# First layer norm split between ScalarE and VectorE, with the second placement stage re-ordered and the segment-row gathers paced by their own completions

A Trainium2 kernel in raw Bass, reviewed for correctness before it was run.

## The reference

~~~python
import numpy as np
import jax
import jax.numpy as jnp
def _softmax(x, axis=-1):
    return jax.nn.softmax(x, axis=axis)
def _gelu(x):
    return jax.nn.gelu(x, approximate=True)
def _silu(x):
    return jax.nn.silu(x)
def _sigmoid(x):
    return jax.nn.sigmoid(x)
def _layernorm(x, axis=-1, eps=1e-05):
    m = jnp.mean(x, axis=axis, keepdims=True)
    v = jnp.var(x, axis=axis, keepdims=True)
    return (x - m) / jnp.sqrt(v + eps)
def _scatter_add(tgt, idx, src, axis=0):
    return tgt.at[idx].add(src)
def _segment_sum(src, seg, n):
    return jax.ops.segment_sum(src, seg, n)
kernel_name = 'mk_gnn_resnorm_d2_gnn_r8_28f723'
def setup_inputs(seed: int=0):
    np.random.seed(seed)
    _w = jnp.asarray
    def _rec_inputs():
        import jax
        import jax.numpy as jnp
        _gk = jax.random.key(seed)
        x = -0.000202 + 1 * jax.random.normal(jax.random.fold_in(_gk, 1), (6250, 128), jnp.float32)
        src = jax.random.randint(jax.random.fold_in(_gk, 2), (100000,), 0, 6250, jnp.int32)
        dst = jnp.minimum((6250 * jax.random.uniform(jax.random.fold_in(_gk, 3), (100000,)) ** 2.0).astype(jnp.int32), 49999)
        _o = jnp.argsort(dst, stable=True)
        src = src[_o]
        dst = dst[_o]
        edge_weight = jax.random.uniform(jax.random.fold_in(_gk, 12), (100000,), jnp.float32, 0.0, 0.999999)
        return (x, src, dst, edge_weight)
    x, src, dst, edge_weight = _rec_inputs()
    def _L0_gnn_setup():
        import jax, jax.numpy as jnp
        import numpy as np
        N_NODES = 6250
        N_EDGES = 100000
        D_IN = 128
        U = 128
        H = 128
        key = jax.random.key(seed)
        ks = jax.random.split(key, 8)
        s = lambda d: 1.0 / np.sqrt(d)
        x = jax.random.normal(ks[0], (N_NODES, D_IN), dtype=jnp.float32)
        edge_index = jax.random.randint(ks[1], (2, N_EDGES), 0, N_NODES, dtype=jnp.int64)
        W1 = jax.random.normal(ks[2], (D_IN, U), dtype=jnp.float32) * s(D_IN)
        b1 = jax.random.normal(ks[3], (U,), dtype=jnp.float32) * 0.01
        W2 = jax.random.normal(ks[4], (2 * U, H), dtype=jnp.float32) * s(2 * U)
        b2 = jax.random.normal(ks[5], (H,), dtype=jnp.float32) * 0.01
        W3 = jax.random.normal(ks[6], (H, H), dtype=jnp.float32) * s(H)
        b3 = jax.random.normal(ks[7], (H,), dtype=jnp.float32) * 0.01
        return {'x': x, 'edge_index': edge_index, 'W1': W1, 'b1': b1, 'W2': W2, 'b2': b2, 'W3': W3, 'b3': b3}
    _L0_gnn_all = _L0_gnn_setup()
    _L0_gnn_in = {k: v for k, v in _L0_gnn_all.items() if k in ('W1', 'b1', 'W2', 'b2', 'W3', 'b3')}
    del _L0_gnn_all
    def _L1_gnn_setup():
        import jax, jax.numpy as jnp
        import numpy as np
        N_NODES = 12500
        N_EDGES = 200000
        D_IN = 128
        D_OUT = 128
        key = jax.random.key(seed)
        k1, k2, k3, k4 = jax.random.split(key, 4)
        X = jax.random.normal(k1, (N_NODES, D_IN), dtype=jnp.float32)
        edge_index = jax.random.randint(k2, (2, N_EDGES), 0, N_NODES, dtype=jnp.int32)
        edge_values = jax.random.uniform(k3, (N_EDGES,), dtype=jnp.float32)
        W = jax.random.normal(k4, (D_OUT, D_IN), dtype=jnp.float32) * 0.01
        b = jnp.zeros((D_OUT,), dtype=jnp.float32)
        return {'X': X, 'edge_index': edge_index, 'edge_values': edge_values, 'W': W, 'b': b}
    _L1_gnn_all = _L1_gnn_setup()
    _L1_gnn_in = {k: v for k, v in _L1_gnn_all.items() if k in ('W', 'b')}
    del _L1_gnn_all
    return {'x': x, 'src': src, 'dst': dst, 'edge_weight': edge_weight, 'L0_gnn_W1': _L0_gnn_in['W1'], 'L0_gnn_b1': _L0_gnn_in['b1'], 'L0_gnn_W2': _L0_gnn_in['W2'], 'L0_gnn_b2': _L0_gnn_in['b2'], 'L0_gnn_W3': _L0_gnn_in['W3'], 'L0_gnn_b3': _L0_gnn_in['b3'], 'L1_gnn_W': _L1_gnn_in['W'], 'L1_gnn_b': _L1_gnn_in['b']}
def reference(x, src, dst, edge_weight, L0_gnn_W1, L0_gnn_b1, L0_gnn_W2, L0_gnn_b2, L0_gnn_W3, L0_gnn_b3, L1_gnn_W, L1_gnn_b):
    import jax
    import jax.numpy as jnp
    def _L0_gnn_ref(x, edge_index, W1, b1, W2, b2, W3, b3):
        import jax, jax.numpy as jnp
        import numpy as np
        N_NODES = 6250
        N_EDGES = 100000
        D_IN = 128
        U = 128
        H = 128
        h = x @ W1 + b1
        src = edge_index[0]
        dst = edge_index[1]
        h_i = h[dst]
        h_j = h[src]
        e = jnp.concatenate([h_i, h_j - h_i], axis=-1)
        m = jax.nn.relu(e @ W2 + b2)
        m = jax.nn.relu(m @ W3 + b3)
        out = jax.ops.segment_max(m, dst, num_segments=N_NODES)
        return jax.nn.relu(out)
    def _L1_gnn_ref(X, edge_index, edge_values, W, b):
        import jax, jax.numpy as jnp
        import numpy as np
        N_NODES = 12500
        N_EDGES = 200000
        D_IN = 128
        D_OUT = 128
        dst = edge_index[0]
        src = edge_index[1]
        msgs = edge_values[:, None] * X[src]
        AX = jax.ops.segment_sum(msgs, dst, num_segments=X.shape[0])
        return jnp.einsum('nd,od->no', AX, W) + b
    edge_index = jnp.stack([src, dst])
    x = _layernorm(x + _L0_gnn_ref(x, edge_index, L0_gnn_W1, L0_gnn_b1, L0_gnn_W2, L0_gnn_b2, L0_gnn_W3, L0_gnn_b3), axis=-1)
    x = _layernorm(x + _L1_gnn_ref(x, edge_index, edge_weight, L1_gnn_W, L1_gnn_b), axis=-1)
    return x
_drawn_inputs = setup_inputs
def setup_inputs(seed=0):
    import zlib
    import numpy as np
    out = dict(_drawn_inputs(seed))
    spreads = {'L1_gnn_b': (0.0, 0.1)}
    factors = {'L0_gnn_b1': 8.0, 'L0_gnn_b2': 8.0, 'L0_gnn_b3': 5.819}
    for name, (base, spread) in spreads.items():
        noise = np.random.default_rng([zlib.crc32(name.encode()), seed]).standard_normal(out[name].shape)
        drawn = base * np.exp(spread * noise) if base else spread * noise
        out[name] = jnp.asarray(drawn.astype(out[name].dtype))
    for name, factor in factors.items():
        out[name] = (out[name] * factor).astype(out[name].dtype)
    return out
~~~

## The kernel before

This version passed the check below.

Parts that the change does not touch are left out, as marked.

~~~python
import concourse.bass as bass
from concourse import mybir
from contextlib import ExitStack
P = 128
D = 128
N = 6250
E = 100000
H = -(-N // P)
NP = P * H
HX = -(-H // 4) * 4
GT = 4
GE = GT * P
TA = 2 * GT
PA = 98
T = PA * TA
EP = T * P
G = T // GT
UN = 4
IT = G // UN
RING = 3 * UN
RB = 6
AHEAD = 4
LATE = 2
BEHIND = 2
BEAT = 5
ITR = G // RING
EPA = TA * P
LASTN = N - (H - 1) * P
LASTE = E - (PA - 1) * EPA
CH = 7
CN = CH * P
NORM = [8, 8, 8, 8, 8, 6, 3]
NC = len(NORM)
XL = 16
NBK = H
SL = 3
CK = 2
FR = P
K = T // CK
GK = GT // CK
SLOTS = SL * FR
KW = D + 1
RW = 400
RD = SL * KW + 1
NF = K
NX = NBK + 1
USED = (CK * P + (SL - 1) * NBK) // SL
NPAIR = (K * USED + NBK * (P - 1)) // P
PU = 20
PL = 10
PS = 5
AHEAD = 4
RR = 3 * UN
RS = RR // GK
SLOT_STEPS = 3
SB = 4
ST = SB * GT
NV = 6
PERM_LAG = 6
PERM_STEPS = 4
RELS = 8192
ROUND = 12582912.0
THIRD = 1.0 / 3.0
NB = -(-H // GT)
LO = 64
WIDE = LO + NX
SPLIT = 4
EPS = 1e-5
WEIGHTS, CONSTS = 6, 14
assert sum(NORM) == H and SPLIT * CH % GT == 0 and H == CH * CH and G % UN == 0 and USED < FR and NF <= NPAIR and NPAIR + NX <= 4 * P and RR % (2 * GK) == 0 and G % SB == 0 and RING % SB == 0 and N < RELS and 0 < LASTE <= EPA and 0 < LASTN <= P
ALU = mybir.AluOpType
ACT = mybir.ActivationFunctionType
AX_X = mybir.AxisListType.X
# ... lines 74 to 76 left out
BF = mybir.dt.bfloat16
def gnn_kernel(nc, x, src, dst, edge_weight, W1, b1, W2, b2, W3, b3, WL, bL, out):
    ds = bass.ds
    IOA = bass.IndirectOffsetOnAxis
    with ExitStack() as ctx:
        def sb(name, shape, dt=F32):
            return ctx.enter_context(nc.sbuf_tensor(name, shape, dt))
        def psum(name, shape):
            return ctx.enter_context(nc.psum_tensor(name, shape, F32))
        def sem(name):
            return ctx.enter_context(nc.semaphore(name))
        def dram(name, shape, dt=F32):
            return nc.dram_tensor(name, shape, dt, kind="Internal").ap()
# ... lines 90 to 250 left out
        COUNT, MANY = GT * NBK, GT * NBK + GK * NBK
# ... lines 252 to 255 left out
        VALS = MANY + GK
        VG = GK * SL * NV
# ... lines 258 to 276 left out
        start_done, start_next = sem("start_done"), sem("start_next")
        full_done, full_sum = sem("full_done"), sem("full_sum")
        places_done, hot_done, placed_ps, placed = map(sem, ("places_done", "hot_done", "placed_ps", "placed"))
        row_ld = [sem(f"row_ld{s}") for s in range(RB)]
        win_ld = [sem(f"win_ld{s}") for s in range(UN)]
        p_ps, p_ev, p_st = map(sem, ("p_ps", "p_ev", "p_st"))
        blk_done, slot_ps, slot_step, slot_done, many_ev = map(sem, ("blk_done", "slot_ps", "slot_step", "slot_done", "many_ev"))
        first_done, occ_ps = sem("first_done"), sem("occ_ps")
        xw_st = sem("xw_st")
        lots_done, firsts_ps, sums_done, begin_ps, moved_done, step_ps, step_done = map(
            sem, ("lots_done", "firsts_ps", "sums_done", "begin_ps", "moved_done", "step_ps", "step_done"))
        turn_done, passed_ps, pairs_done, zero_st = map(sem, ("turn_done", "passed_ps", "pairs_done", "zero_st"))
        fat_zero = sem("fat_zero")
        far_done, act_hot = sem("far_done"), sem("act_hot")
        q_ld = [sem(f"q_ld{s}") for s in range(RING)]
        oh_done, m1_done, relu1, z_done, relu2, run_done, t_done, run_ev = map(
            sem, ("oh_done", "m1_done", "relu1", "z_done", "relu2", "run_done", "t_done", "run_ev"))
        run_st = [sem(f"run_st{s}") for s in range(UN)]
        seg_ld = [sem(f"seg_ld{k}") for k in range(NC)]
        x1_sum, var_done, std_done, rstd_done, x1_done = map(
            sem, ("x1_sum", "var_done", "std_done", "rstd_done", "x1_done"))
        res_done = sem("res_done")
        rel_ready, perm_step, perm_ready, vals_ps, vals_in = map(sem, ("rel_ready", "perm_step", "perm_ready", "vals_ps", "vals_in"))
        rel_split, rel_ps, rel_rows_done, rel_st = map(sem, ("rel_split", "rel_ps", "rel_rows_done", "rel_st"))
        xw_ps, xw_even, xw_odd = map(sem, ("xw_ps", "xw_even", "xw_odd"))
        pick_done, later_done, keys_done = map(sem, ("pick_done", "later_done", "keys_done"))
        at_ps, at_ev, fat_ps, fat_ev = map(sem, ("at_ps", "at_ev", "fat_ps", "fat_ev"))
        fat_st = [sem(f"fat_st{s}") for s in range(RS)]
        pair_ld = row_ld + win_ld
        node_hot_done, sum_ps, sum_done, out_done, out_st = map(sem, ("node_hot_done", "sum_ps", "sum_done", "out_done", "out_st"))
        def grp(i, r, n=UN):
            return n * i + r
        def i_of(i, r, n=UN):
            return n // UN * i + r // UN
        def runs(i, r, n=UN):
            return not isinstance(i, int) or 0 <= n * i + r < G
        def old(i, r, n=UN):
            return not isinstance(i, int) or n * i + r >= 0
        def turn_of(i, r):
            return RING // SB * i + r // SB
        ROWS0 = [len(range(r, G, RB)) for r in range(RB)]
        WINS0 = [len(range(r, G, UN)) for r in range(UN)]
        PAIRS0 = [16 * (ROWS0[r] + (IT if r < UN else 0)) for r in range(RB)] + [16 * (GT * WINS0[r] + GK * IT) for r in range(UN)]
        def on_act(r):
            return r % 4 != 3
        def by_act(i, r):
            return sum(map(on_act, range(PU))) * i + sum(map(on_act, range(r)))
        def batch(b):
            return range(b * GT, min(H, (b + 1) * GT))
        tiles = tab.rearrange("(f p) w -> f p w", p=P)
# ... lines 327 to 329 left out
        def _(pool):
# ... lines 331 to 342 left out
            nc.gpsimd.iota(iota_f[:], pattern=[[1, P]], base=0, channel_multiplier=0, **kw).then_inc(consts, 1)
            pool.wait_ge(consts_a, 6)
            nc.gpsimd.affine_select(out=ident[:], in_=ident[:], compare_op=ALU.not_equal, fill=1.0, base=0,
                                    pattern=[[-1, P]], channel_multiplier=1).then_inc(consts, 1)
# ... lines 347 to 356 left out
            nc.gpsimd.affine_select(out=corner[:], in_=corner[:], compare_op=ALU.not_equal, fill=1.0, base=1 - P,
                                    pattern=[[1, P]], channel_multiplier=P).then_inc(consts, 1)
            pool.wait_ge(consts, CONSTS - 1)
            nc.gpsimd.affine_select(out=diff[:], in_=ident[:], compare_op=ALU.not_equal, fill=-1.0, base=-1,
                                    pattern=[[1, P]], channel_multiplier=-1).then_inc(consts, 1)
            pool.wait_ge(wt_ld, 16 * WEIGHTS)
            nc.gpsimd.tensor_tensor(wpq[:, 0, :], w2[:, 0, :], w2[:, 1, :], ALU.subtract).then_inc(wpq_done, 1)
            nc.gpsimd.tensor_copy(wpq[:, 1, :], w2[:, 1, :]).then_inc(wpq_done, 1)
            beats = {1: (wT_ps, 2), 2: (wf_ps, 1), 8: (pq_ps, 2 * (HX // GT)), 9: (start_next, 1)}
            beats.update({k: (xT_ps, 2 * k - 1) for k in range(3, 8)})
            pool.wait_ge(dst_st, 16)
            for c in range(CH):
                k = c % len(edge_rows)
                pool.wait_ge(tile_found, c + 1)
                if c >= len(edge_rows):
                    pool.wait_ge(counted, c - len(edge_rows) + 1)
                for h in range(CH):
                    if (c * CH + h) % BEAT == 0 and (c * CH + h) // BEAT in beats:
                        pool.wait_ge(*beats[(c * CH + h) // BEAT])
                    pool.indirect_dma_start(edge_rows[k][:, h, :], None, dst_tab[:, :],
                                            IOA(ap=tile_i[:, c * CH + h:c * CH + h + 1], axis=0)).then_inc(tile_rows[k], 16)
            pool.wait_ge(q_st, 16 * (HX // GT))
            pool.wait_ge(p_ev, HX // GT)
            for g in range(G):
                if g >= AHEAD:
                    pool.wait_ge(m1_done, g - AHEAD + 1)
                for j in range(GT):
                    t = GT * g + j
                    pool.indirect_dma_start(qg[:, g % RING, j, :], None, q_tab[:, :], IOA(ap=src_ti[:, t:t + 1], axis=0)).then_inc(q_ld[g % RING], 16)
            for s in range(UN):
                pool.wait_ge(run_st[s], 16 * IT)
            pool.wait_ge(vals_ps, G)
            beats = {24: (rstd_done, 2), 28: (x1_sum, 3), 32: (rstd_done, 3), 36: (x1_sum, 4), 40: (rstd_done, 4), 44: (x1_sum, 5), 46: (rstd_done, 5)}
            for h in range(H):
                if h in beats:
                    pool.wait_ge(*beats[h])
                pool.indirect_dma_start(rows[:, h, :], None, seg_tab[:, :],
                                        IOA(ap=end_i[:, h:h + 1], axis=0)).then_inc(seg_ld[chunk_of[h]], 16)
            pool.wait_ge(fat_zero, 1)
            pool.wait_ge(zero_st, 16 * (NPAIR - NF + NX))
            for u in range(G // 2):
                if u + 1 < G // 2:
                    pool.wait_ge(fat_ps, 2 * GK * (u + 2))
                pool.wait_ge(at_ev, 2 * u + 2)
                pool.wait_ge(keys_done, 2 * u + 2)
                for k in range(2 * GK * u, 2 * GK * (u + 1)):
                    pool.wait_ge(fat_ev, k + 1)
                    pool.indirect_dma_start(tab[:, :], IOA(ap=row_at[0:FR, k:k + 1], axis=0), fat[0:FR, k % RR, :], None).then_inc(fat_st[k // GK % RS], 16)
        @block.sync
        def _(sp):
            ev = lambda a: a[0:(PA - 1) * EPA].rearrange("(p j) -> p j", j=EPA)
            tail = lambda a: a[(PA - 1) * EPA:E].rearrange("(a j) -> a j", a=1)
            cut = 96
            sp.dma_start(dst_i[0:cut, :], ev(dst)[0:cut, :]).then_inc(dst_ld, 16)
            sp.wait_ge(pads_set, 2)
            sp.dma_start(prev_i[1:PA, :], ev(dst)[:, EPA - 1:EPA], allow_slow_non_contiguous=True).then_inc(dst_ld, 16)
            sp.dma_start(dst_i[cut:PA - 1, :], ev(dst)[cut:PA - 1, :]).then_inc(dst_ld, 16)
# ... lines 414 to 462 left out
            for g in range(G + LATE):
                if g + UN < G:
                    sp.wait_ge(m1_done, g + 1)
                    sp.sem_inc(sp_waited, 1)
                    windows(p_tab, g + UN)
                if LATE <= g and g - LATE + RB < G:
                    sp.wait_ge(run_done, g - LATE + 1)
                    sp.sem_inc(sp_waited, 1)
                    rows0(g - LATE + RB)
                if g % 8 == 7 and NF + g // 8 < NPAIR:
                    sp.dma_start(tiles[NF + g // 8], zeros[:, :]).then_inc(zero_st, 16)
            sp.wait_ge(rel_rows_done, len(rel_banks))
# ... lines 475 to 495 left out
            def xw_store(b):
                sp.wait_ge((xw_even, xw_odd)[b % 2], b // 2 + 1)
                sp.dma_start(xw_tab.rearrange("(h p) d -> p h d", p=P)[:, b * GT:(b + 1) * GT, :], xw[:, b * GT:(b + 1) * GT, :]
                             ).then_inc(x_ld[b] if b < UN else xw_st, 16)
            for g in range(UN, 2 * UN):
                sp.wait_ge(pick_done, g - UN + 1)
# ... lines 502 to 536 left out
            for c, cols in enumerate(norm_cols):
                sp.wait_ge(out_done, c + 1)
                end = min(cols.stop, H - 1)
                sp.dma_start(node(out[cols.start * P:end * P, :]), acc[:, cols.start:end, :]).then_inc(out_st, 16)
            sp.dma_start(out[(H - 1) * P:N, :], acc[0:LASTN, H - 1, :]).then_inc(out_st, 16)
            sp.wait_ge(out_st, 16 * (NC + 1))
        @block.scalar
        def _(act):
# ... lines 545 to 556 left out
            def pq_copy(k):
                for a, to in enumerate((p_sb, q_sb)):
                    act.wait_ge(pq_ps, 2 * k + a + 1)
                    nc.scalar.activation(to[:, k * GT:(k + 1) * GT, :], by_block(pq_banks[k % 2][:, a, :]), ACT.Copy).then_inc(pq_sb, 1)
# ... lines 561 to 567 left out
            for k in range(2, HX // GT + 3, 2):
# ... lines 569 to 571 left out
                for a in (k - 2, k - 1):
                    if a < HX // GT:
                        pq_copy(a)
            def place(stage, b):
                _, offs = nc.values_load_multi_w_load_instructions(
                    col_off_i[0:1, b * GT:(b + 1) * GT], engines=bass.OrderedEngineSet([mybir.EngineType.Activation]), min_val=0, max_val=NP,
                    skip_runtime_bounds_check_because="a count of full nodes in the columns before is below the count of nodes")
                act.wait_ge(placed_ps, stage * NB + b + 1)
                for j, h in enumerate(batch(b)):
                    if stage * H + h > 0:
                        act.wait_ge(placed, stage * H + h)
                    nc.scalar.activation(compact_T[stage][:, ds(offs[j], P)], place_ps[b % len(place_ps)][:, j * P:(j + 1) * P],
                                         ACT.Copy).then_inc(placed, 1)
            act.wait_ge(q_st, 16 * (HX // GT))
            for b in range(NB):
                act.wait_ge(places_done, 1 + (batch(b)[0] >= SPLIT * CH))
                place(0, b)
            for b in range(HX // GT):
                act.wait_ge(p_ps, b + 1)
# ... lines 591 to 607 left out
                act.wait_ge(run_ev, grp(i, r) + 1)
                act.dma_start(seg_tab.rearrange("(g t e) d -> g e t d", e=P, t=GT)[ds(grp(i, r), 1)].rearrange("a e t d -> (a e) t d"),
                              run_e[:, r % UN, :, :]).then_inc(run_st[r % UN], 16)
            def many_copy(i, r):
                act.wait_ge(slot_done, grp(i, r) + 1)
                nc.scalar.activation(many[0:NBK, ds(GK * grp(i, r), GK)], s_ps[0:NBK, r % 2, MANY:MANY + GK], ACT.Copy).then_inc(many_ev, 1)
            def step0(i, r):
                for part, lag in ((relu_1, 2), (relu_2, 3), (run_copy, 4), (many_copy, 2), (store, 4)):
                    if runs(i, r - lag):
                        part(i, r - lag)
            for r in range(UN):
                step0(0, r)
            with act.Fori(1, IT) as i:
                for r in range(UN):
                    step0(i, r)
            for r in range(4):
                step0(IT, r)
            def roots(n, c):
                act.wait_ge(var_done, n * NC + c + 1)
                cols = norm_cols[c]
                nc.scalar.activation(std[:, cols], mv[:, cols, 1], ACT.Sqrt, bias=eps[:]).then_inc(std_done, 1)
            for c, cols in enumerate(norm_cols):
                roots(0, c)
                act.wait_ge(rstd_done, c + 1)
                for h in range(cols.start, cols.stop):
                    last = nc.scalar.activation(x1[:, h, :], x1_sums[:, h, :], ACT.Identity, bias=shift_by[:, h:h + 1], scale=rstd[:, h:h + 1])
                last.then_inc(x1_done, 1)
                for b in range(NB):
                    if chunk_of[batch(b)[-1]] + BEHIND == c:
                        place(1, b)
            for b in range(NB):
                if chunk_of[batch(b)[-1]] + BEHIND >= NC:
                    place(1, b)
            for b in range(0, HX // GT, 2):
                act.wait_ge(xw_ps, b + 1)
                nc.scalar.activation(xw[:, b * GT:(b + 1) * GT, :], by_block(place_ps[b % len(place_ps)]), ACT.Copy).then_inc(xw_even, 1)
            def row_at_ev(i, r):
                act.wait_ge(at_ps, grp(i, r, RING) + 1)
                nc.scalar.activation(row_at[0:FR, ds(GK * grp(i, r, RING), GK)], s_ps[0:FR, r % 2, 0:GK], ACT.Identity, bias=iota_p[0:FR, :]).then_inc(at_ev, 1)
            def fat_copy(i, r):
                for c in range(GK):
                    k = (GK * r + c) % RR
                    act.wait_ge(fat_ps, GK * grp(i, r, RING) + c + 1)
                    if c == 0 and old(i, r - RS, RING):
                        act.wait_ge(fat_st[r % RS], 16 * GK * (RING // RS * i + r // RS))
                    for q in range(SL):
                        last = nc.scalar.activation(fat[0:FR, k, q * KW:q * KW + D], fat_bank[r % 3][0:FR, c, q * P:(q + 1) * P], ACT.Copy,
                                                    scale=slot_cols[:, ds(2 * SL * (GK * grp(i, r, RING) + c) + 2 * q + 1, 1)])
                    last.then_inc(fat_ev, 1)
            def step1(i, r):
                row_at_ev(i, r)
                fat_copy(i, r)
            act.wait_ge(fat_zero, 1)
            for r in range(RING):
# ... lines 662 to 676 left out
            def third_hots(i, n):
                for r in range(n + 1):
                    if r < n and on_act(r):
                        key_far(i, r)
                    if r > 0 and on_act(r - 1):
                        key_hot(i, r - 1)
            third_hots(0, PU)
            with act.Fori(1, NPAIR // PU) as i:
                third_hots(i, PU)
            third_hots(NPAIR // PU, NPAIR % PU)
            for c, cols in enumerate(norm_cols):
                roots(1, c)
                act.wait_ge(rstd_done, NC + c + 1)
                for h in range(NORM[c]):
                    k = cols.start + h
                    last = nc.scalar.activation(acc[:, k, :], acc[:, k, :], ACT.Identity, bias=shift_by[:, k:k + 1], scale=rstd[:, k:k + 1])
                last.then_inc(out_done, 1)
        @block.vector
        def _(dve):
# ... lines 696 to 700 left out
            V = nc.vector
# ... lines 702 to 725 left out
            def node_partition(c):
# ... lines 727 to 730 left out
                V.scalar_tensor_tensor(node_oh[0:PA, s, 0:CN], iota_n[0:PA, :], last_c[:, c:c + 1], above[0:PA, s, 0:CN],
                                       ALU.is_le, ALU.mult).then_inc(node_oh_done, 1)
            def node_tile(c):
                cols = slice(c * CH, (c + 1) * CH)
# ... lines 735 to 739 left out
                link(V.tensor_tensor(tile_of[:, cols], tile_in[:, cols], found[:, :, TA], ALU.add))
                V.tensor_copy(tile_i[:, cols], tile_of[:, cols]).then_inc(tile_found, 1)
            for c in range(CH + 1):
                if c < CH:
# ... lines 744 to 777 left out
            def places(n, a, b, known):
                new = slice((0, SPLIT * CH + CH)[n], known)
                cols = slice(a, b)
                dve.wait_ge(counted, -(-known // CH))
                V.scalar_tensor_tensor(start[:, new], tile_of[:, new], float(P), below[:, new], ALU.mult, ALU.add).then_inc(start_done, 1)
                dve.wait_ge(start_next, n + 1)
                V.tensor_tensor(full[:, cols], end_ps[:, cols], start[:, cols], ALU.is_gt).then_inc(full_done, 1)
                V.tensor_scalar(end_i[:, cols], end_ps[:, cols], -1.0, 0.0, ALU.add, ALU.max)
                dve.wait_ge(full_sum, n + 1)
# ... lines 787 to 789 left out
                link(V.scalar_tensor_tensor(in_col[:, cols], in_col_ps[:, cols], 1.0, full[:, cols], ALU.add, ALU.mult))
                V.tensor_scalar(in_col[:, cols], in_col[:, cols], -1.0, None, ALU.add).then_inc(places_done, 1)
                dve.wait_ge(places_done, n + 1)
            def one_hots(columns):
# ... lines 794 to 824 left out
            def rows_of(i, r):
                s = r % 2
                dve.wait_ge(slot_ps, grp(i, r, RING) + 1)
                V.tensor_scalar(third[:], s_ps[:, s, COUNT:COUNT + GK * NBK], THIRD, ROUND, ALU.mult, ALU.add).then_inc(slot_step, 1)
            def firsts_of(i, r):
                step = SLOT_STEPS * grp(i, r, RING)
# ... lines 831 to 836 left out
                V.tensor_tensor_scan(first_b[:, r % 2, :, :].rearrange("p c b -> p (c b)"), keep[:, :, :].rearrange("p c b -> p (c b)"),
                                     rows3[:, :, :].rearrange("p c b -> p (c b)"), 0.0, ALU.mult, ALU.add).then_inc(first_done, 1)
            def slots_of(i, r):
                s = r % 2
                dve.wait_ge(occ_ps, grp(i, r, RING) + 1)
                V.tensor_tensor(picked[:, :, :], s_ps[:, s, 0:GT * NBK].rearrange("p (t b) -> p t b", b=NBK), blk_oh[:, s, :, :], ALU.mult).then_inc(slot_step, 1)
                dve.wait_ge(slot_step, SLOT_STEPS * grp(i, r, RING) + SLOT_STEPS)
                V.tensor_reduce(slot_t[:, ds(GT * grp(i, r, RING), GT)], picked[:, :, :], axis=AX_X, op=ALU.add).then_inc(slot_done, 1)
# ... lines 845 to 861 left out
            def slot_thirds(i, r):
                dve.wait_ge(slot_done, grp(i, r, RING) + SB)
                V.tensor_scalar(slot_third[:], batch_of_slots(i, r), -1.0, THIRD, ALU.add, ALU.mult).then_inc(perm_step, 1)
            def slot_rows(i, r):
                dve.wait_ge(perm_step, PERM_STEPS * turn_of(i, r) + 1)
                V.tensor_scalar(slot_row[:], slot_third[:], ROUND, ROUND, ALU.add, ALU.subtract).then_inc(perm_step, 1)
            def slot_columns(i, r):
                dve.wait_ge(perm_step, PERM_STEPS * turn_of(i, r) + 2)
                V.scalar_tensor_tensor(slot_q[:], slot_row[:], -float(SL), batch_of_slots(i, r), ALU.mult, ALU.add).then_inc(perm_step, 1)
            def slot_hots(i, r):
                dve.wait_ge(perm_step, PERM_STEPS * turn_of(i, r) + 3)
# ... lines 873 to 893 left out
            def scan(i, r):
# ... lines 895 to 899 left out
                if old(i, r - 1, RING):
                    dve.wait_ge(run_done, grp(i, r, RING))
                    first = run[:, 1 - s, GE - 1:GE]
                V.tensor_tensor_scan(run[:, s, :], row_bc[:, r % RB, GE:2 * GE], z_ps[:, s, :], first, ALU.mult, ALU.max).then_inc(run_done, 1)
            def step0(i, r):
                b = r - PERM_LAG
# ... lines 906 to 947 left out
            def moments(c, v):
# ... lines 949 to 951 left out
                for h in range(NORM[c]):
                    last = V.bn_aggr(mv[:, norm_cols[c].start + h, :], part[:, h, :])
                last.then_inc(var_done, 1)
            def scales(n, c):
                cols = norm_cols[c]
                dve.wait_ge(std_done, n * NC + c + 1)
                link(V.reciprocal(rstd[:, cols], std[:, cols]))
                V.scalar_tensor_tensor(shift_by[:, cols], mv[:, cols, 0], -1.0, rstd[:, cols], ALU.mult, ALU.mult).then_inc(rstd_done, 1)
            dve.wait_ge(m1_done, G)
            dve.wait_ge(t_done, G)
            dve.wait_ge(many_ev, G)
            link(V.tensor_scalar(many[:], many[:], 1.0, THIRD, ALU.add, ALU.mult))
            V.tensor_scalar(lots[:], many[:], ROUND, ROUND, ALU.add, ALU.subtract).then_inc(lots_done, 1)
            dve.wait_ge(lots_done, 1)
            one_hots(range(min(H, hot_late)))
            dve.wait_ge(firsts_ps, 1)
            V.tensor_copy(firsts[:], firsts_bank)
            link(V.tensor_scalar(moved[:], firsts_bank[0:NX], -1.0, float(FR), ALU.mult, ALU.add))
            link(V.scalar_tensor_tensor(lots[:], moved[:], is_last[0:NX, :], lots[:], ALU.mult, ALU.max))
            link(V.tensor_tensor_scan(total[:], lots[:], lots[:], 0.0, ALU.add, ALU.max))
            link(V.tensor_scalar(last_f[:], total[:, K - 1:K], float(FR - 1), None, ALU.add))
# ... lines 973 to 978 left out
            dve.wait_ge(begin_ps, 1)
            link(V.tensor_scalar(begin[:], begin_bank, float(FR), None, ALU.mult))
            V.tensor_scalar(moved[:], moved[:], begin[:, :], None, ALU.add).then_inc(moved_done, 1)
            V.tensor_tensor(turn[:], begin_bank, last_f[:], ALU.add).then_inc(turn_done, 1)
# ... lines 983 to 991 left out
            dve.wait_ge(step_ps, 1)
            link(V.tensor_scalar(step_hi[:], step_bank, 1.0 / 256.0, ROUND, ALU.mult, ALU.add))
            link(V.tensor_scalar(step_hi[:], step_hi[:], ROUND, 256.0, ALU.subtract, ALU.mult))
            V.tensor_copy(step_b[0:LO, :], step_hi[0:LO])
            V.tensor_tensor(step_b[LO:WIDE, :], step_bank[LO:WIDE], step_hi[LO:WIDE], ALU.subtract).then_inc(step_done, 1)
            dve.wait_ge(passed_ps, 1)
            V.tensor_scalar(acc_at[:], passed_bank[0:1, :], float(NBK - 1), float(P), ALU.min, ALU.mult)
            V.tensor_scalar(end_at[:], end_bank, -1.0, 0.0, ALU.add, ALU.max).then_inc(pairs_done, 1)
            for k, bank in enumerate(rel_banks):
                dve.wait_ge(rel_ps, k + 1)
                n = min(GE, -(-SL * K // P) * P - k * GE)
                V.tensor_copy(rel_rows[:, k * GE:k * GE + n], bank[:, 0:n]).then_inc(rel_rows_done, 1)
            for k in range(UN):
                dve.wait_ge(run_st[k], 16 * IT)
            one_hots(range(hot_late, H))
            for c, cols in enumerate(norm_cols):
                dve.wait_ge(seg_ld[c], 16 * NORM[c])
                for h in range(cols.start, cols.stop):
                    last = V.scalar_tensor_tensor(x1_sums[:, h, :], rows[:, h, :], full[:, h:h + 1], x_sb[:, h, :], ALU.mult, ALU.add)
                last.then_inc(x1_sum, 1)
                dve.wait_ge(x1_sum, c + 1)
                moments(c, x1_sums[:, cols, :])
                scales(0, c)
            def picks(i, r):
                s = r % UN
                dve.wait_ge(row_ld[s], 16 * (ROWS0[s] + i_of(i, r, RING) + 1))
                if old(i, r - UN, RING):
                    dve.wait_ge(fat_ps, GK * (grp(i, r - UN, RING) + 1))
                for j in range(CK):
                    last = V.tensor_scalar(pick[:, s, j, :], row_bc[:, s, 0:GK * SLOTS], node_id[:, j:j + 1], None, ALU.is_equal)
                last.then_inc(pick_done, 1)
            def later_blocks(i, r):
                s = r % UN
                if old(i, r - UN, RING):
                    dve.wait_ge(at_ps, grp(i, r - UN, RING) + 1)
                V.tensor_tensor(later[:, s, :, :], iota_f[0:WIDE, 0:FR].unsqueeze(1).to_broadcast([WIDE, GK, FR]),
                                firsts[:, ds(GK * grp(i, r, RING), GK)].unsqueeze(2).to_broadcast([WIDE, GK, FR]), ALU.is_ge).then_inc(later_done, 1)
            def keys(i, r):
                k = GK * r % RR
                if old(i, r - RS, RING):
                    dve.wait_ge(fat_st[r % RS], 16 * GK * (RING // RS * i + r // RS))
                V.tensor_copy(fat[:, k:k + GK, 0:SL * KW].rearrange("p c (q w) -> p c q w", w=KW)[:, :, :, D],
                              slot_cols[:, ds(2 * SL * GK * grp(i, r, RING), 2 * SL * GK)].rearrange("p (c q v) -> p c q v", q=SL, v=2)[:, :, :, 0]
                              ).then_inc(keys_done, 1)
            def step1(i, r):
                if runs(i, r, RING):
                    later_blocks(i, r)
                    picks(i, r)
                if runs(i, r - LATE, RING):
                    keys(i, r - LATE)
            def bias_added(c):
                cols = norm_cols[c]
                V.tensor_tensor(acc[:, cols, :], acc[:, cols, :], bl_bc[:, :].unsqueeze(1).to_broadcast([P, NORM[c], D]), ALU.add).then_inc(res_done, 1)
            dve.wait_ge(x1_done, NC)
            for r in range(UN):
                picks(0, r)
            dve.wait_ge(placed, 2 * H)
            dve.wait_ge(late_ld, 32)
            for r in range(UN):
                later_blocks(0, r)
            for b in range(1, HX // GT, 2):
                dve.wait_ge(xw_ps, b + 1)
                V.tensor_copy(xw[:, b * GT:(b + 1) * GT, :], by_block(place_ps[b % len(place_ps)])).then_inc(xw_odd, 1)
            dve.wait_ge(xw_ps, HX // GT)
            V.memset(fat[:, :, SL * KW:], 0.0).then_inc(fat_zero, 1)
            for r in range(LATE):
                keys(0, r)
            for r in range(UN, RING):
                step1(0, r)
                if r < UN + UN:
                    bias_added(r - UN)
            with dve.Fori(1, ITR) as i:
                for r in range(RING):
                    step1(i, r)
            for r in range(G - RING * ITR + LATE):
                step1(ITR, r)
            for c in range(UN, NC):
                bias_added(c)
            dve.wait_ge(res_done, NC)
            def pair_hot(i, r):
                dve.wait_ge(pair_ld[r % PL], PAIRS0[r % PL] + 16 * (PU // PL * i + r // PL + 1))
# ... lines 1073 to 1101 left out
            dve.wait_ge(sum_done, NPAIR)
            for c in range(NC + 1):
                if c >= 1:
                    scales(1, c - 1)
                if c < NC:
                    moments(c, acc[:, norm_cols[c], :])
        @block.tensor
        def _(pe):
# ... lines 1110 to 1172 left out
            def places(n, a, b):
# ... lines 1174 to 1178 left out
                mm(col_full_ps[:, a:b], lhsT=ones[:], rhs=full[:, a:b], start=True, stop=True).then_inc(full_sum, 1)
            def place(stage, b):
                src = (p_sb, x1)[stage]
                pe.wait_ge(hot_done, stage * H + batch(b)[-1] + 1)
                if b >= len(place_ps):
                    pe.wait_ge(placed, stage * H + (b - len(place_ps) + 1) * GT)
# ... lines 1185 to 1284 left out
                    step0(i, r)
            for r in range(G - RING * ITR + PERM_LAG + 1):
                step0(ITR, r)
            pe.wait_ge(lots_done, 1)
            mm(firsts_bank, lhsT=after_w[:], rhs=lots[:], start=True, stop=True).then_inc(firsts_ps, 1)
            pe.wait_ge(sums_done, 1)
            mm(begin_bank, lhsT=after[0:NX, 0:NX], rhs=last_f[:], start=True, stop=True).then_inc(begin_ps, 1)
            pe.wait_ge(moved_done, 1)
            mm(step_bank, lhsT=diff_w[:], rhs=moved[:], start=True, stop=True).then_inc(step_ps, 1)
            pe.wait_ge(turn_done, 2)
            pe.wait_ge(run_ev, G)
            mm(end_bank, lhsT=turn[:], rhs=ident[0:NX, 0:NX], start=True, stop=True)
            mm(passed_bank, lhsT=ones[0:NX, :], rhs=passed[:], start=True, stop=True).then_inc(passed_ps, 1)
            pe.wait_ge(rel_split, 1)
            for k, bank in enumerate(rel_banks):
                for a in range(k * GE, min((k + 1) * GE, SL * K), P):
                    n = min(P, SL * K - a)
                    last = nc.tensor.transpose(bank[0:n, a - k * GE:a - k * GE + P], rel_f[:, a:a + n], ident[:])
                last.then_inc(rel_ps, 1)
            pe.wait_ge(rel_rows_done, len(rel_banks))
            for b in range(NB):
                pe.wait_ge(x1_done, chunk_of[batch(b)[-1]] + 1)
                place(1, b)
            pe.wait_ge(placed, 2 * H)
            for b in range(HX // GT):
                if b >= len(place_ps):
                    pe.wait_ge((xw_even, xw_odd)[b % 2], (b - len(place_ps)) // 2 + 1)
                for j in range(GT):
                    h = b * GT + j
                    last = mm(place_ps[b % len(place_ps)][:, j * P:(j + 1) * P], lhsT=compact_T[1][:, h * P:(h + 1) * P], rhs=wlT[:], start=True, stop=True)
                last.then_inc(xw_ps, 1)
            def rows_at(i, r):
                s = r % 2
                pe.wait_ge(later_done, grp(i, r, RING) + 1)
                if old(i, r - 2, RING):
                    pe.wait_ge(at_ev, grp(i, r - 2, RING) + 1)
                for c in range(GK):
                    last = mm(s_ps[0:FR, s, c:c + 1], lhsT=later[:, r % UN, c, :], rhs=step_b[:, ds(GK * grp(i, r, RING) + c, 1)], start=True, stop=True)
                last.then_inc(at_ps, 1)
            def fat_rows(i, r):
                pe.wait_ge(pick_done, grp(i, r, RING) + 1)
                pe.wait_ge(win_ld[r % UN], 16 * (GT * WINS0[r % UN] + GK * (i_of(i, r, RING) + 1)))
                for c in range(GK):
# ... lines 1328 to 1347 left out
            def pair_sum(i, r):
# ... lines 1349 to 1351 left out
                for q in range(SL):
                    if q == SL - 1 and on_act(r):
                        pe.wait_ge(act_hot, by_act(i, r) + 1)
                    last = mm(sum_bank[r % PS], lhsT=node_hot[:, r % PS, q, :], rhs=loaded[:, r % PL, q * KW:q * KW + D], start=q == 0, stop=q == SL - 1)
# ... lines 1356 to 1364 left out
_INS = ["x", "src", "dst", "edge_weight", "L0_gnn_W1", "L0_gnn_b1", "L0_gnn_W2", "L0_gnn_b2", "L0_gnn_W3", "L0_gnn_b3",
        "L1_gnn_W", "L1_gnn_b"]
def kernel(**inputs):
# ... lines 1368 to 1372 left out
    for name in _INS:
        a = np.ascontiguousarray(inputs[name])
        arrays[f"in_{name}_dram"] = a
        args.append(nc.dram_tensor(f"in_{name}_dram", a.shape, mybir.dt.from_np(a.dtype), kind="ExternalInput").ap())
    out = nc.dram_tensor("out_dram", (N, D), F32, kind="ExternalOutput").ap()
# ... lines 1378 to 1381 left out
~~~

## The change

The change takes the normalised `x1` of the last four column chunks off ScalarE and computes it on VectorE with a multiply and an add in one instruction, so that ScalarE can start the second-stage placement copies sooner. A new semaphore, `x1_late`, reports the VectorE chunks, while `x1_done` now counts only the first `EARLY` chunks. ScalarE interleaves the remaining square roots with the placements in a fixed order. The GpSimd gathers of the segment rows no longer pace themselves by norm progress: every `REST` gathers they pause until the gather `FLY` positions back has landed.

~~~diff
--- before.py
+++ after.py
@@ -20,9 +20,11 @@
 RING = 3 * UN
 RB = 6
 AHEAD = 4
 LATE = 2
-BEHIND = 2
+EARLY = 3
+REST = 8
+FLY = 2
 BEAT = 5
 ITR = G // RING
 EPA = TA * P
 LASTN = N - (H - 1) * P
@@ -294,8 +296,9 @@
         run_st = [sem(f"run_st{s}") for s in range(UN)]
         seg_ld = [sem(f"seg_ld{k}") for k in range(NC)]
         x1_sum, var_done, std_done, rstd_done, x1_done = map(
             sem, ("x1_sum", "var_done", "std_done", "rstd_done", "x1_done"))
+        x1_late = sem("x1_late")
         res_done = sem("res_done")
         rel_ready, perm_step, perm_ready, vals_ps, vals_in = map(sem, ("rel_ready", "perm_step", "perm_ready", "vals_ps", "vals_in"))
         rel_split, rel_ps, rel_rows_done, rel_st = map(sem, ("rel_split", "rel_ps", "rel_rows_done", "rel_st"))
         xw_ps, xw_even, xw_odd = map(sem, ("xw_ps", "xw_even", "xw_odd"))
@@ -385,12 +388,12 @@
                     pool.indirect_dma_start(qg[:, g % RING, j, :], None, q_tab[:, :], IOA(ap=src_ti[:, t:t + 1], axis=0)).then_inc(q_ld[g % RING], 16)
             for s in range(UN):
                 pool.wait_ge(run_st[s], 16 * IT)
             pool.wait_ge(vals_ps, G)
-            beats = {24: (rstd_done, 2), 28: (x1_sum, 3), 32: (rstd_done, 3), 36: (x1_sum, 4), 40: (rstd_done, 4), 44: (x1_sum, 5), 46: (rstd_done, 5)}
             for h in range(H):
-                if h in beats:
-                    pool.wait_ge(*beats[h])
+                if h > 0 and h % REST == 0:
+                    landed = h - FLY
+                    pool.wait_ge(seg_ld[chunk_of[landed]], 16 * (landed - norm_cols[chunk_of[landed]].start + 1))
                 pool.indirect_dma_start(rows[:, h, :], None, seg_tab[:, :],
                                         IOA(ap=end_i[:, h:h + 1], axis=0)).then_inc(seg_ld[chunk_of[h]], 16)
             pool.wait_ge(fat_zero, 1)
             pool.wait_ge(zero_st, 16 * (NPAIR - NF + NX))
@@ -625,20 +628,29 @@
             def roots(n, c):
                 act.wait_ge(var_done, n * NC + c + 1)
                 cols = norm_cols[c]
                 nc.scalar.activation(std[:, cols], mv[:, cols, 1], ACT.Sqrt, bias=eps[:]).then_inc(std_done, 1)
-            for c, cols in enumerate(norm_cols):
+            def places_of(c):
+                for b in range(NB):
+                    if chunk_of[batch(b)[-1]] == c:
+                        place(1, b)
+            for c, cols in enumerate(norm_cols[:EARLY]):
                 roots(0, c)
                 act.wait_ge(rstd_done, c + 1)
                 for h in range(cols.start, cols.stop):
                     last = nc.scalar.activation(x1[:, h, :], x1_sums[:, h, :], ACT.Identity, bias=shift_by[:, h:h + 1], scale=rstd[:, h:h + 1])
                 last.then_inc(x1_done, 1)
-                for b in range(NB):
-                    if chunk_of[batch(b)[-1]] + BEHIND == c:
-                        place(1, b)
-            for b in range(NB):
-                if chunk_of[batch(b)[-1]] + BEHIND >= NC:
-                    place(1, b)
+            places_of(0)
+            roots(0, 3)
+            places_of(1)
+            roots(0, 4)
+            places_of(2)
+            places_of(3)
+            roots(0, 5)
+            places_of(4)
+            roots(0, 6)
+            places_of(5)
+            places_of(6)
             for b in range(0, HX // GT, 2):
                 act.wait_ge(xw_ps, b + 1)
                 nc.scalar.activation(xw[:, b * GT:(b + 1) * GT, :], by_block(place_ps[b % len(place_ps)]), ACT.Copy).then_inc(xw_even, 1)
             def row_at_ev(i, r):
@@ -1011,8 +1023,13 @@
                 last.then_inc(x1_sum, 1)
                 dve.wait_ge(x1_sum, c + 1)
                 moments(c, x1_sums[:, cols, :])
                 scales(0, c)
+                if c >= EARLY:
+                    dve.wait_ge(rstd_done, c + 1)
+                    for h in range(cols.start, cols.stop):
+                        last = V.tensor_scalar(x1[:, h, :], x1_sums[:, h, :], rstd[:, h:h + 1], shift_by[:, h:h + 1], ALU.mult, ALU.add)
+                    last.then_inc(x1_late, 1)
             def picks(i, r):
                 s = r % UN
                 dve.wait_ge(row_ld[s], 16 * (ROWS0[s] + i_of(i, r, RING) + 1))
                 if old(i, r - UN, RING):
@@ -1041,9 +1058,10 @@
                     keys(i, r - LATE)
             def bias_added(c):
                 cols = norm_cols[c]
                 V.tensor_tensor(acc[:, cols, :], acc[:, cols, :], bl_bc[:, :].unsqueeze(1).to_broadcast([P, NORM[c], D]), ALU.add).then_inc(res_done, 1)
-            dve.wait_ge(x1_done, NC)
+            dve.wait_ge(x1_done, EARLY)
+            dve.wait_ge(x1_late, NC - EARLY)
             for r in range(UN):
                 picks(0, r)
             dve.wait_ge(placed, 2 * H)
             dve.wait_ge(late_ld, 32)
@@ -1302,9 +1320,13 @@
                     last = nc.tensor.transpose(bank[0:n, a - k * GE:a - k * GE + P], rel_f[:, a:a + n], ident[:])
                 last.then_inc(rel_ps, 1)
             pe.wait_ge(rel_rows_done, len(rel_banks))
             for b in range(NB):
-                pe.wait_ge(x1_done, chunk_of[batch(b)[-1]] + 1)
+                c = chunk_of[batch(b)[-1]]
+                if c < EARLY:
+                    pe.wait_ge(x1_done, c + 1)
+                else:
+                    pe.wait_ge(x1_late, c - EARLY + 1)
                 place(1, b)
             pe.wait_ge(placed, 2 * H)
             for b in range(HX // GT):
                 if b >= len(place_ps):
~~~

## The check

The check is the build for the chip, then a run in the instruction-level simulator with its race detector on. The run must end, and the outputs must be finite and agree with the reference within bounds. The ways it can end:

A. it passes
B. a data race: two accesses to the same memory (SBUF, PSUM or DRAM) that nothing orders, a PSUM bank conflict among them
C. a semaphore race: a wait that different increments can meet, or an increment or clear that is not ordered with a wait and can change what the wait sees
D. deadlock or hang: instructions wait on each other for ever, whether the build finds the cycle, the simulator stops, or the run times out
E. NaN or inf turns up in an output or on the way
F. wrong values: finite, but they differ from the reference by more than the check allows
G. a read of memory that was never written or still holds another tile's data, or an access out of bounds
H. the build refuses the kernel: no space, an operand or instruction that the hardware rules do not allow, or a check of the builder such as low-precision accumulation
I. the chip stops the program with an error

## The review, before the run

**Gather pacing on Pool (least trusted).** The old `beats` waited on `rstd_done` and `x1_sum`, which VectorE increments in its own order. The new wait is on the gathers' own DMA semaphore: `pool.wait_ge(seg_ld[chunk_of[landed]], 16 * (landed - norm_cols[chunk_of[landed]].start + 1))`.

`NORM = [8, 8, 8, 8, 8, 6, 3]` gives chunk starts 0, 8, 16, 24, 32, 40, 46.
- The pauses at h = 8, 16, 24, 32, 40 take `landed` = 6, 14, 22, 30, 38, so each waits for 16 × 7 = 112. All eight gathers of that chunk are already issued on that semaphore, with nothing between them, for a total of 128.
- At h = 48, `landed` = 46. The wait is for 16, and gathers 46 and 47 are both in flight (total 32).

All thresholds are reachable, so this does not hang. However, 112 does not identify gather `landed`. Any seven of the eight can meet it, or a mixture of partial increments. The Trainium skill's "DMA: Bandwidth & Descriptors" says that two DMAs in flight sharing one semaphore can fill each other's count, and that completion needs one semaphore per in-flight slot. Nothing orders gather 7's increment after the wait that is meant for gather 6.

The data is unharmed: VectorE still waits for `16 * NORM[c]` before reading `rows`, and nothing is reused on the strength of the pause. The wait is nevertheless ambiguous in itself. The other DMA waits in view take the full total of what is outstanding, among them `seg_ld` in VectorE, `zero_st`, `q_st`, `run_st`, and `fat_st` per slot. If the detector treats Pool's queue as first-in-first-out, the wait passes; otherwise it is reported at h = 8.

**ScalarE/VectorE/PE cycle.**
- The batches per chunk are {0,1}, {2,3}, {4,5}, {6,7}, {8,9}, {10}, {11,12}, so `places_of` keeps b ascending as `placed` requires.
- `places_of(0)` needs `x1_done` ≥ 1. `roots(0, 3)` needs `var_done` ≥ 4, which VectorE reaches after `std_done` 3, already given.
- `roots(0, 4)` needs chunk 4's moments, which follow chunk 3's VectorE normalisation. `places_of(3)` needs `x1_late` ≥ 1, available after `std_done` 4.
- `roots(0, 5)`, `places_of(4)`, `roots(0, 6)`, `places_of(5)` and `places_of(6)` follow the same pattern. No cycle.

**Counts.** `x1_done` reaches 3 and `x1_late` reaches 4. PE waits `c + 1` for c < 3 and `c - EARLY + 1` up to 4. VectorE waits `EARLY` and `NC - EARLY`. No visible consumer still asks `x1_done` for seven. Each semaphore has one incrementing engine.

**`x1` across engines.** Early chunks are columns 0–23 and batch 5 ends at 23, so no batch mixes writers. Batch 11 spans chunks 5 and 6, but `x1_late` ≥ 4 covers both. Safe.

**`x1_sums`, `rstd`, `shift_by`.** VectorE waits on `x1_sum` and then `rstd_done` before its normalisation, and `reciprocal` is linked before `shift_by`. The second norm rewrites `rstd` only after VectorE has waited for both `x1_done` and `x1_late`. Safe.

**`std` and `mv`.** Each chunk has its own columns, and `var_done` and `std_done` still alternate. Safe.

**Aliasing of `x1` or `rows`.** The allocations are not shown. Before VectorE writes late `x1` it has observed ScalarE through `std_done` 4 and PE through `rel_ps`. Gathers below h = 24 already ran without beats. Small risk remains.

**Operands and numerics.** `V.tensor_scalar` takes two `[P, 1]` scalars from `rstd` and `shift_by`, the pair ScalarE used as scale and bias. It computes the same affine result. No new PSUM access and no new tile; one extra semaphore.

Chances: A 29%, B 5%, C 57%, D 4%, E 1%, F 1%, G 1%, H 2%, I 0%.

Forecast: C.

## The result

The version failed with a semaphore race.

~~~text
SemaphoreRace: Pool (I-2830) waits for semaphore $209 seg_ld0 >= 112, which can be met by Pool (I-2806) (incremented it to 16), Pool (I-2809) (incremented it to 32), Pool (I-2812) (incremented it to 48), Pool (I-2815) (incremented it to 64), Pool (I-2818) (incremented it to 80), Pool (I-2821) (incremented it to 96), Pool (I-2824) (incremented it to 112) and also by Pool (I-2809) (incremented it to 32), Pool (I-2812) (incremented it to 48), Pool (I-2815) (incremented it to 64), Pool (I-2818) (incremented it to 80), Pool (I-2821) (incremented it to 96), Pool (I-2824) (incremented it to 112), Pool (I-2827) (incremented it to 128): on hardware the wait may pass after either.
~~~

## The repair

A later version passed the same check. Against the failing version:

~~~diff
--- before.py
+++ after.py
@@ -16,19 +16,19 @@
 EP = T * P
 G = T // GT
 UN = 4
 IT = G // UN
 RING = 3 * UN
 RB = 6
 AHEAD = 4
 LATE = 2
 EARLY = 3
-REST = 8
+RESTS = [8, 16, 24, 32, 40, 46]
 FLY = 2
 BEAT = 5
 ITR = G // RING
 EPA = TA * P
 LASTN = N - (H - 1) * P
 LASTE = E - (PA - 1) * EPA
 CH = 7
 CN = CH * P
 NORM = [8, 8, 8, 8, 8, 6, 3]
@@ -292,18 +292,20 @@
         far_done, act_hot = sem("far_done"), sem("act_hot")
         q_ld = [sem(f"q_ld{s}") for s in range(RING)]
         oh_done, m1_done, relu1, z_done, relu2, run_done, t_done, run_ev = map(
             sem, ("oh_done", "m1_done", "relu1", "z_done", "relu2", "run_done", "t_done", "run_ev"))
         run_st = [sem(f"run_st{s}") for s in range(UN)]
         seg_ld = [sem(f"seg_ld{k}") for k in range(NC)]
         x1_sum, var_done, std_done, rstd_done, x1_done = map(
             sem, ("x1_sum", "var_done", "std_done", "rstd_done", "x1_done"))
         x1_late = sem("x1_late")
+        rest_ld = dict(zip([h - FLY for h in RESTS], q_ld))
+        landed = {h: 16 * (GT * len(range(k, G, RING)) + 1) for k, h in enumerate(rest_ld)}
         res_done = sem("res_done")
         rel_ready, perm_step, perm_ready, vals_ps, vals_in = map(sem, ("rel_ready", "perm_step", "perm_ready", "vals_ps", "vals_in"))
         rel_split, rel_ps, rel_rows_done, rel_st = map(sem, ("rel_split", "rel_ps", "rel_rows_done", "rel_st"))
         xw_ps, xw_even, xw_odd = map(sem, ("xw_ps", "xw_even", "xw_odd"))
         pick_done, later_done, keys_done = map(sem, ("pick_done", "later_done", "keys_done"))
         at_ps, at_ev, fat_ps, fat_ev = map(sem, ("at_ps", "at_ev", "fat_ps", "fat_ev"))
         fat_st = [sem(f"fat_st{s}") for s in range(RS)]
         pair_ld = row_ld + win_ld
         node_hot_done, sum_ps, sum_done, out_done, out_st = map(sem, ("node_hot_done", "sum_ps", "sum_done", "out_done", "out_st"))
@@ -384,23 +386,22 @@
                 if g >= AHEAD:
                     pool.wait_ge(m1_done, g - AHEAD + 1)
                 for j in range(GT):
                     t = GT * g + j
                     pool.indirect_dma_start(qg[:, g % RING, j, :], None, q_tab[:, :], IOA(ap=src_ti[:, t:t + 1], axis=0)).then_inc(q_ld[g % RING], 16)
             for s in range(UN):
                 pool.wait_ge(run_st[s], 16 * IT)
             pool.wait_ge(vals_ps, G)
             for h in range(H):
-                if h > 0 and h % REST == 0:
-                    landed = h - FLY
-                    pool.wait_ge(seg_ld[chunk_of[landed]], 16 * (landed - norm_cols[chunk_of[landed]].start + 1))
+                if h in RESTS:
+                    pool.wait_ge(rest_ld[h - FLY], landed[h - FLY])
                 pool.indirect_dma_start(rows[:, h, :], None, seg_tab[:, :],
-                                        IOA(ap=end_i[:, h:h + 1], axis=0)).then_inc(seg_ld[chunk_of[h]], 16)
+                                        IOA(ap=end_i[:, h:h + 1], axis=0)).then_inc(rest_ld.get(h, seg_ld[chunk_of[h]]), 16)
             pool.wait_ge(fat_zero, 1)
             pool.wait_ge(zero_st, 16 * (NPAIR - NF + NX))
             for u in range(G // 2):
                 if u + 1 < G // 2:
                     pool.wait_ge(fat_ps, 2 * GK * (u + 2))
                 pool.wait_ge(at_ev, 2 * u + 2)
                 pool.wait_ge(keys_done, 2 * u + 2)
                 for k in range(2 * GK * u, 2 * GK * (u + 1)):
                     pool.wait_ge(fat_ev, k + 1)
@@ -1011,19 +1012,22 @@
             V.tensor_scalar(end_at[:], end_bank, -1.0, 0.0, ALU.add, ALU.max).then_inc(pairs_done, 1)
             for k, bank in enumerate(rel_banks):
                 dve.wait_ge(rel_ps, k + 1)
                 n = min(GE, -(-SL * K // P) * P - k * GE)
                 V.tensor_copy(rel_rows[:, k * GE:k * GE + n], bank[:, 0:n]).then_inc(rel_rows_done, 1)
             for k in range(UN):
                 dve.wait_ge(run_st[k], 16 * IT)
             one_hots(range(hot_late, H))
             for c, cols in enumerate(norm_cols):
-                dve.wait_ge(seg_ld[c], 16 * NORM[c])
+                dve.wait_ge(seg_ld[c], 16 * (NORM[c] - sum(h in rest_ld for h in range(cols.start, cols.stop))))
+                for h in range(cols.start, cols.stop):
+                    if h in rest_ld:
+                        dve.wait_ge(rest_ld[h], landed[h])
                 for h in range(cols.start, cols.stop):
                     last = V.scalar_tensor_tensor(x1_sums[:, h, :], rows[:, h, :], full[:, h:h + 1], x_sb[:, h, :], ALU.mult, ALU.add)
                 last.then_inc(x1_sum, 1)
                 dve.wait_ge(x1_sum, c + 1)
                 moments(c, x1_sums[:, cols, :])
                 scales(0, c)
                 if c >= EARLY:
                     dve.wait_ge(rstd_done, c + 1)
                     for h in range(cols.start, cols.stop):
~~~

## Which parts matter

Each of these was run through the same check:

- the repair without its part at lines 1020 to 1020 (from `dve.wait_ge(seg_ld[c], 16 * NORM[c])`) of the failing version: deadlocked ("DeadlockException: Deadlock detected! / simulate(): machine quiescent with 29 timeline(s) still parked — deadlock: /   core 0 I-11830: parked on SemWait { wait: SyncWait { sync_type: semaphore, id: 235, ant_name: Some("pick_done"), wait_mode: sem_ge_imm, wait_value: Some(1), wait_reg: None }, receive_overhead_ns: 0 }")

## Why

**The fault.** Three pieces of the change conflict: `REST = 8`, `FLY = 2`, and the pause

`pool.wait_ge(seg_ld[chunk_of[landed]], 16 * (landed - norm_cols[chunk_of[landed]].start + 1))`

The gathers it counts all end in `.then_inc(seg_ld[chunk_of[h]], 16)`.

At h = 8 the pause sets `landed` to 6. Column 6 lies in chunk 0, which starts at 0, so the wait is for 16 × 7 = 112. By then Pool has issued gathers 0 to 7, all eight of chunk 0, on `seg_ld0`. Their total is 128, and no wait stands between them.

Seven completions suffice, and nothing says which seven. The message lists two ways: I-2806 to I-2824, or I-2809 to I-2827. Its eight instruction numbers are three apart, and the waiter I-2830 comes next. They therefore read as gathers 0 to 6, or gathers 1 to 7. In the second set gather 0 need not have landed when the wait passes. Both printed sets contain gather 6, but by the count alone gathers 0 to 5 and 7 would do as well. The wait was meant to say "gather 6 has landed", and the count cannot say it.

By the same arithmetic the later pauses are faulty too. At h = 16, 24, 32 and 40 the wait is again 112 against 128 outstanding. At h = 48 it is 16 against 32. The report names only the first.

**The repair.** The gather that a pause waits for now signals another semaphore. `rest_ld` maps columns 6, 14, 22, 30, 38 and 44 to `q_ld[0]` to `q_ld[5]`. The increment becomes `rest_ld.get(h, seg_ld[chunk_of[h]])`, and the pause becomes `pool.wait_ge(rest_ld[h - FLY], landed[h - FLY])`.

G is 196 and RING is 12, so positions 0 to 3 of `q_ld` carry 17 groups and positions 4 and 5 carry 16, each group with GT = 4 gathers. The thresholds are 16 × 69 = 1104 and 16 × 65 = 1040. Each is everything its semaphore ever receives in the lines shown, so only one set of increments meets it. The ambiguity is cured, not hidden.

VectorE must follow, because one increment has left `seg_ld` in chunks 0 to 5. Its wait drops to 112 in chunks 0 to 4 and 80 in chunk 5, stays 48 in chunk 6, and gains a wait on `rest_ld[h]` for each diverted column.

The run without that part shows it is needed. VectorE still waits for 128 on `seg_ld0`, which now receives 112. In code order that wait comes before the first `picks`, the code that increments `pick_done`. The printed waiter is parked on `pick_done` at 1. The report does not name its engine. It fits `sp.wait_ge(pick_done, g - UN + 1)` at g = UN, since PE would stop earlier, at `x1_done`. This part is the companion of the cure, not the cure itself.

**What has nothing to do with it.** `x1_late`, the reordered `roots` and `places_of`, and the VectorE normalisation stay unchanged in the passing version. Moving the last pause from 48 to 46 does not cure anything alone: with the old counting, `landed` = 44 would wait for 80 while six gathers (96) are out.

**Not settled.** The Pool-side lines of the repair were not run apart, and nothing shows why 46 was chosen. `FLY = 1` would make every pause wait for all that is outstanding on its semaphore (128, or 32 at h = 48). That smaller repair was not run.

## On a chip

The wait really is ambiguous on a chip: the Trainium skill's "DMA: Bandwidth & Descriptors" says in-flight DMAs that share a semaphore fill each other's count. By the code shown, though, it would only end a pacing pause early, because VectorE reads `rows` only after `16 * NORM[c]` and Pool reuses no buffer on the strength of the pause. No chip run is shown.

## The review in hindsight

The forecast was right. The deciding step was to set the threshold against what was outstanding: "All eight gathers of that chunk are already issued on that semaphore, with nothing between them, for a total of 128", and then "112 does not identify gather `landed`". The tool's two sets are two cases of the review's "Any seven of the eight can meet it" in instruction numbers, at the h = 8 that the review named; both happen to contain gather 6. The review also separated the ambiguous wait from the data, which the full-total wait in VectorE protects.

One doubt stayed open longer than it needed to: "If the detector treats Pool's queue as first-in-first-out, the wait passes". The page the review itself relied on says that DMAs through one engine or queue are not ordered in their writes and that nothing orders DMAs across the 16 engines, so on a chip a queue order could not have made the wait sound. How the detector models the queue is a separate question, which that page does not answer, so some hedge was fair; it may account for part of the 29% left on a pass.

## What to carry to other kernels

When a wait is meant to report that one particular DMA has landed, add up every increment that may have been issued on that semaphore by the time the wait can pass, landed or in flight. If the threshold is below that total, and no wait has held the later DMAs back until the earlier ones landed, different DMAs can meet it, even when all come from one queue. Wait for the full total, hold the later DMAs back until the earlier ones have landed, or give that DMA a semaphore on which its increment completes the count. If an increment is moved to another semaphore, lower each wait on the old one that counted it, or that wait can hang, and give the consumer a wait on the new one, or it can read before the data has landed.
